# A change to a kernel

A Trainium2 kernel in raw Bass. Each change is traced through the code before it is run; then its result is given, and at the end why.

## The inputs

From the reference program:

~~~python
kernel_name = 'mk_decoder_preln_d2_seqx_r8_d6f03a'
~~~

The reference program's inputs, by name, type and shape:

~~~text
x: float32 [32, 56, 128]
ctx_1024: float32 [32, 1500, 128]
L0_attn_Wq: float32 [128, 128]
L0_attn_Wk: float32 [128, 128]
L0_attn_Wv: float32 [128, 128]
L0_attn_rel_table: float32 [255, 16]
L0_attn_gamma: float32 [128]
L0_attn_beta: float32 [128]
L0_xattn_Wq: float32 [128, 1024]
L0_xattn_bq: float32 [1024]
L0_xattn_Wk: float32 [128, 1024]
L0_xattn_bk: float32 [1024]
L0_xattn_Wv: float32 [128, 1024]
L0_xattn_bv: float32 [1024]
L0_xattn_Wo: float32 [1024, 128]
L0_xattn_bo: float32 [128]
L0_ffn_Wg: float32 [128, 8]
L0_ffn_W1: float32 [8, 128, 512]
L0_ffn_b1: float32 [8, 512]
L0_ffn_W2: float32 [8, 512, 128]
L0_ffn_b2: float32 [8, 128]
L1_attn_k1: float32 [16, 128]
L1_attn_k2: float32 [16, 128]
L1_attn_k3: float32 [16, 128]
L1_attn_a1: float32 [16, 64, 1]
L1_attn_a2: float32 [16, 64, 1]
L1_attn_b1: float32 [16, 64, 1]
L1_attn_b2: float32 [16, 64, 1]
L1_attn_c: float32 [16, 64, 1]
L1_attn_value_weight: float32 [16, 128, 64]
L1_attn_output_weight: float32 [16, 128, 64]
L1_xattn_Wq: float32 [128, 128]
L1_xattn_Wk: float32 [128, 128]
L1_xattn_Wv: float32 [128, 128]
L1_xattn_Wo: float32 [128, 128]
L1_ffn_shared_gate: float32 [256, 128]
L1_ffn_shared_up: float32 [256, 128]
L1_ffn_shared_down: float32 [128, 256]
L1_ffn_gate_w: float32 [8, 128, 256]
L1_ffn_up_w: float32 [8, 128, 256]
L1_ffn_down_w: float32 [8, 256, 128]
L1_ffn_router_w: float32 [8, 128]
L1_ffn_routing_bias: float32 [8]
~~~

## The kernel

This version passes the check below. Parts that the changes do not touch are left out, as marked.

~~~python
import numpy as np
import concourse.bass as bass
from contextlib import ExitStack
from concourse import mybir
ALU = mybir.AluOpType
ACT = mybir.ActivationFunctionType
F32 = mybir.dt.float32
BF16 = mybir.dt.bfloat16
F16 = mybir.dt.float16
I32 = mybir.dt.int32
U32 = mybir.dt.uint32
AX = mybir.AxisListType.X
B, S, D, H = 32, 56, 128, 16
NT = 16
# ... lines 15 to 29 left out
    def wait_ge(self, sem, n):
        if self.had.get(id(sem), 0) < n:
            self.had[id(sem)] = n
            self.e.wait_ge(sem, n)
class Signal:
    def __init__(self, sem, base, step):
        self.sem, self.base, self.step = sem, base, step
# ... lines 37 to 44 left out
def decoder(nc, a, out):
    with ExitStack() as ctx:
# ... lines 47 to 49 left out
        def signal(name, total, step=1, over=None):
            name = over or name
            if name not in sems:
                sems[name] = [ctx.enter_context(nc.semaphore(name)), 0]
            s = Signal(sems[name][0], sems[name][1], step)
            sems[name][1] += total * step
            return s
        ps = ctx.enter_context(nc.psum_tensor("ps", [128, 8, 512], F32))
        XR = sb("XR", [128, NT, D])
        ident = sb("ident", [128, 128])
# ... lines 60 to 71 left out
        def mem(n, dt=F32):
            w = n if dt == F32 else (n + 1) // 2
            place["used"] += w
            assert place["used"] <= ARENA_WORDS, place["used"]
            o = place["used"] - w if place["low"] else ARENA_WORDS - place["used"]
            v = ARENA[:, o:o + w]
            return v if dt == F32 else v.bitcast(dt)
# ... lines 79 to 113 left out
        def ln_turn(e, w, k, t, bk, free):
# ... lines 115 to 118 left out
            e.transpose(ps[:, bk, 0:128], ln_row(k, t)[0], ident[:, :]).then_inc(ln(TURN, k, t)[0], 1)
            free[bk] = ln(OUT, k, t)
        def ln_copy(e, w, k, t, bk):
            w.wait_ge(*ln(TURN, k, t))
            e.copy(XT[k % 2][:, 128 * t:128 * t + 128], ps[:, bk, 0:128]).then_inc(ln(OUT, k, t)[0], 1)
# ... lines 124 to 129 left out
        def final_pe(e, w, k, t, free, banks=(7, 7)):
# ... lines 131 to 139 left out
        free = [None] * 8
        tabled, p2_exp = signal("tabled", 1), signal("p2_exp", 1)
        def first_sp(e, w):
            xv = a["x"].rearrange("(t h) s d -> h s t d", h=2)
            for n in range(4):
                sl = slice(4 * n, 4 * n + 4)
# ... lines 146 to 148 left out
                if n == 0:
                    e.dma_start(ident[:, :], a["c_ident"]).then_inc(id_in.sem, 16)
# ... lines 151 to 154 left out
        def l0_attn():
# ... lines 156 to 179 left out
            doubled, v_mm, v_cp = signal("doubled", 8), signal("v_mm", 8), signal("v_cp", 8)
# ... lines 181 to 193 left out
            def load(e, w):
                for n, dst in (("Wq", wq), ("Wk", wk), ("Wv", wv)):
                    e.dma_start(dst, a["L0_attn_" + n]).then_inc(w_in.sem, 16)
                for n, dst in (("gamma", gam), ("beta", bet)):
                    e.dma_start(dst, a["L0_attn_" + n].rearrange("(o d) -> o d", o=1).broadcast_to([128, 128])) \
# ... lines 199 to 202 left out
                for ap, f, lo, hi in rel_parts:
                    src = bass.AP(rt.tensor, (6 - ap) * 16 + 56 * (lo - 16 * ap), [[56, hi - lo], [112, 8], [1, 56]])
                    e.dma_start(relb[lo - 56 * f:hi - 56 * f, :, f, :], src).then_inc(rel_in.sem, 16)
            def prep_pool(e, w):
                e.memset(bT[0:112, :, :], 0.0).then_inc(bias_zero.sem, 1)
            def pe(e, w):
                def scores(t):
# ... lines 210 to 214 left out
                    for r in range(2):
                        rows = slice(64 * r, 64 * r + 64)
                        for b in range(2):
                            c = 64 * (2 * t + b)
                            m = e.matmul(ps[64 * b:64 * b + 64, b0 + r, 0:448], qT[rows, c:c + 64],
                                         Km[rows, t % 2, b].rearrange("p h k -> p (h k)"), start=True, stop=True)
                    m.then_inc(scored.sem, 1)
                    free[b0] = free[b0 + 1] = shifted(t + 1)
                def project(n):
                    w.wait_ge(*w_in(3))
                    w.wait_ge(*ln_out(0, 4 * n + 3))
                    sl = slice(512 * n, 512 * n + 512)
# ... lines 227 to 231 left out
                    for v in (2 * n, 2 * n + 1):
# ... lines 233 to 239 left out
                        m.then_inc(v_mm.sem, 1)
                        free[bk] = v_cp(v + 1)
                for n in range(5):
# ... lines 243 to 245 left out
                    if n == 4:
                        w.wait_ge(*rel_in(len(rel_parts)))
                        for half in range(2):
                            bk = 2 + half
                            w.wait_ge(*free[bk])
                            for i in range(4):
                                m = e.transpose(ps[0:112, bk, 56 * i:56 * i + 56],
                                                relb[0:56, 4 * half + i].rearrange("p f k -> p (f k)"), ident[0:56, 0:56])
# ... lines 254 to 258 left out
                for t in range(NT + 5):
                    if t + 1 < NT:
                        scores(t + 1)
                    if t == 1:
                        w.wait_ge(*v_cp(8))
# ... lines 264 to 273 left out
                    if 0 <= u < NT:
                        w.wait_ge(*exped(u + 1))
                        for q in range(2):
                            bk = at["P", u, q]
                            w.wait_ge(*free[bk])
                            for k in range(4):
                                pr = 4 * q + k
                                m = e.transpose(ps[0:112, bk, 128 * k:128 * k + 128],
                                                E[:, u % 3, 2 * pr:2 * pr + 2, :].rearrange("p h k -> p (h k)"), ident[:, :])
# ... lines 283 to 300 left out
            def dve(e, w):
                for n in range(6):
# ... lines 303 to 313 left out
                    if n >= 2:
                        w.wait_ge(*par_in(1))
                        for v in (2 * n - 4, 2 * n - 3):
                            w.wait_ge(*v_mm(v + 1))
                            e.tensor_tensor(Vb[0:112, 4 * v:4 * v + 4, :, 0:16],
                                            ps[0:112, 4 + v % 4, :].rearrange("p (b c n) -> p b c n", b=4, c=8),
                                            pm[0:112].rearrange("p (c n) -> p c n", c=8).unsqueeze(1)
                                            .broadcast_to([112, 4, 8, 16]), ALU.mult).then_inc(v_cp.sem, 1)
# ... lines 322 to 370 left out
            def act(e, w):
                for n in range(5):
# ... lines 373 to 375 left out
                    if n:
                        b0 = 2
                        sl = slice(512 * n - 512, 512 * n)
                        w.wait_ge(*q_mm(n))
                        e.copy(qT[:, sl], ps[:, b0, :]).then_inc(q_cp.sem, 1)
                        w.wait_ge(*k_mm(n))
                        e.copy(kT[:, sl], ps[:, b0 + 1, :]).then_inc(k_cp.sem, 1)
                for t in range(NT + 5):
                    if t == 1:
                        for g in range(4):
                            w.wait_ge(*base_mm(g + 1))
                            e.copy(base[:, :, 2 * g:2 * g + 2, :].rearrange("p t c n -> p c t n"),
                                   ps[:, 4 + g, :].rearrange("p (c t n) -> p c t n", c=2, t=NT)).then_inc(base_cp.sem, 1)
                    u = t - 1
                    if 0 <= u < NT:
                        for q in range(2):
# ... lines 392 to 394 left out
                            e.copy(PT[0:112, u % 2, 4 * q:4 * q + 4, :],
# ... lines 396 to 403 left out
            def pool(e, w):
# ... lines 405 to 412 left out
                for n in range(5):
# ... lines 414 to 416 left out
                    if n:
                        for v in (2 * n - 2, 2 * n - 1):
                            w.wait_ge(*ln_out(0, 2 * v + 1))
                            if v >= 2:
                                w.wait_ge(*v_mm(v - 1))
# ... lines 422 to 450 left out
        def l0_xattn():
# ... lines 452 to 480 left out
            v_mm, v_cp = signal("v_mm", B), signal("v_cp", B)
# ... lines 482 to 486 left out
            def load(e, w):
                for dst, src in loads:
                    e.dma_start(dst, src).then_inc(xw_in.sem, 16)
# ... lines 490 to 492 left out
            def prep_dve(e, w):
# ... lines 494 to 496 left out
                e.tensor_copy(idb, ident[:, :]).then_inc(consts.sem, 1)
                e.tensor_copy(bvr, bv.unsqueeze(2).broadcast_to([128, 8, 128])).then_inc(bv_wide.sem, 1)
            def pe_queries(e, w, j):
                p, hf = divmod(j, 2)
                x = xT[:, 256 * p:256 * p + 256].rearrange("p (b s) -> p b s", s=64)[:, :, 0:56]
                w.wait_ge(*ln_out(1, 2 * p + 1))
                for c in range(4):
                    w.wait_ge(*free[Q_BANK + c // 2])
                    m = e.matmul(ps[:, Q_BANK + c // 2, 224 * (c % 2):224 * (c % 2) + 224],
                                 wq[:, 128 * (4 * hf + c):128 * (4 * hf + c) + 128], x, start=True, stop=True)
                m.then_inc(q_mm.sem, 1)
                free[Q_BANK] = free[Q_BANK + 1] = q_cp(j + 1)
            def pe_keys(e, w, j):
                p, hf = divmod(j, 2)
                for c in range(4):
                    w.wait_ge(*free[K_BANK + c // 2])
                    m = e.matmul(ps[:, K_BANK + c // 2, 224 * (c % 2):224 * (c % 2) + 224],
                                 wk[:, 128 * (4 * hf + c):128 * (4 * hf + c) + 128], ck[:, 4 * p:4 * p + 4, :], start=True, stop=True)
                m.then_inc(k_mm.sem, 1)
                free[K_BANK] = free[K_BANK + 1] = k_cp(j + 1)
            def pe_values(e, w, t):
                wr = wv.rearrange("p (c r d) -> p r c d", c=8, r=2)
                for b in range(2):
# ... lines 520 to 523 left out
                    m.then_inc(v_mm.sem, 1)
                    free[V_BANK + b] = v_cp(2 * t + b + 1)
# ... lines 526 to 538 left out
            def pe(e, w):
                queries, keys, values = (lambda t, f=f: f(e, w, t) for f in (pe_queries, pe_keys, pe_values))
                def scores(t):
# ... lines 542 to 548 left out
                    for c in range(8):
                        i = (pair + c // 4) % 3
                        for b in range(2):
                            n = 56 * (2 * (t % 2) + b)
                            for r in range(2):
                                rows = slice(64 * r, 64 * r + 64)
                                m = e.matmul(ps[64 * b:64 * b + 56, r ^ b, 56 * c:56 * c + 56], qT[rows, i, c % 4, n:n + 56],
                                             kT[rows, i, c % 4, n:n + 56], start=False, stop=True, skip_group_check=True)
                    m.then_inc(scored.sem, 1)
                    free[0] = free[1] = shifted(t + 1)
                def turn(t):
                    w.wait_ge(*divided(t + 1))
                    for g in range(2):
                        w.wait_ge(*free[T_BANK + g])
                        for k in range(4):
                            m = e.transpose(ps[:, T_BANK + g, 128 * k:128 * k + 128],
                                            E[:, t % 3, 4 * g + k].rearrange("p r k -> p (r k)"), ident[:, :])
                        m.then_inc(turned.sem, 1)
                        free[T_BANK + g] = p_cp(2 * t + g + 1)
                def apply(t):
                    w.wait_ge(*v_cp(2 * t + 2))
# ... lines 570 to 610 left out
            def dve_half(e, w, j, dst, bank, bias, mm, cp):
# ... lines 612 to 614 left out
                e.tensor_tensor(dst[:, j % 3].rearrange("p (g c) n -> p g c n", g=2),
# ... lines 616 to 661 left out
            def act_values(e, w, t):
                if t >= 2:
                    w.wait_ge(*applied(t - 1))
                for b in range(2):
                    w.wait_ge(*v_mm(2 * t + b + 1))
                    e.copy(V[0:120, t % 2, b, :], ps[0:120, V_BANK + b, :]).then_inc(v_cp.sem, 1)
            def front_act(e, w):
                act_values(e, w, 0)
                w.wait_ge(*xb_mm(1))
                e.copy(xb, ps[:, 0, 0:128]).then_inc(xb_cp.sem, 1)
            def act(e, w):
                early = stages[2].parts["early_act"]
                for t in range(NT + 1):
                    if 1 <= t <= NT:
                        for g in range(2):
# ... lines 677 to 679 left out
                            e.copy(PT[:, 4 * g:4 * g + 4, :], ps[:, T_BANK + g, :].rearrange("p (k n) -> p k n", k=4)) \
# ... lines 681 to 686 left out
                    if 1 <= t <= NT:
                        for b in range(2):
# ... lines 689 to 691 left out
                            e.copy(CT[:, :, 64 * b:64 * b + 64], ps[:, C_BANK + b, :].rearrange("p (c n) -> p c n", c=8)) \
# ... lines 693 to 698 left out
            def pool(e, w):
# ... lines 700 to 703 left out
                for t in range(NT + 1):
# ... lines 705 to 724 left out
                    if t + 1 < NT:
                        w.wait_ge(*v_mm(2 * t + 4))
# ... lines 727 to 734 left out
        def l0_ffn():
# ... lines 736 to 759 left out
            tri = mem(128)
# ... lines 761 to 782 left out
            loads += [(rec[:, :, 1024:1028], a[p + "b1"].rearrange("e f c -> f e c")),
                      (rec[:, :, 1028:1156], a[p + "b2"].unsqueeze(0).broadcast_to([128, 8, 128])),
                      (rev, a["c_rev"]), (val, a["c_valid"]), (tri, a["c_tristrict"]), (pad[0], a["c_pad0"]), (pad[1], a["c_pad1"]),
# ... lines 786 to 795 left out
            scattered = [signal("scattered%d" % c, 2 * (b - a), 16) for c, (a, b) in enumerate(SPLIT)]
            xs_in = [signal("xs_in%d" % d, 2, 16, over=o) for d, o in enumerate(("rel_in", "xw_in", "id_in"))]
            x_turn, x_cp, w_cp = signal("x_turn", len(groups), over="doubled"), signal("x_cp", len(groups), over="base_cp"), signal("w_cp", NI)
            up_mm, gated, down_mm, y_cp = (signal(n, c) for n, c in (("up_mm", NI), ("gated", 4 * NI), ("down_mm", NI), ("y_cp", NI)))
            y_out = [signal("y_out%d" % r, (NI + 7 - r) // 8, 16, over=o) for r, o in
                     enumerate(("x_in0", "x_in1", "x_in2", "x_in3", "w_in", "gb_in", "head_in", "par_in"))]
# ... lines 802 to 806 left out
            def load(e, w):
                for dst, src in loads:
                    e.dma_start(dst, src).then_inc(f0_in.sem, 16)
# ... lines 810 to 814 left out
            def load_slots(e, w, c):
                w.wait_ge(*scattered[c](2 * (SPLIT[c][1] - SPLIT[c][0])))
                w.wait_ge(*tabled(1))
                for d, (lo, hi) in enumerate(parts_of[c]):
# ... lines 819 to 822 left out
            def early_sp(e, w):
                q = "L1_attn_"
                row = lambda n: a[q + n].rearrange("(o n) -> o n", o=1).broadcast_to([128, 1024])
                for dst, n in ((rowA[:, 0:1024], "a1"), (rowA[:, 1024:], "a2"), (rowB[:, 0:1024], "b1"), (rowB[:, 1024:], "b2"),
                               (rowC, "c")):
                    e.dma_start(dst, row(n)).then_inc(rows_in.sem, 16)
# ... lines 829 to 869 left out
            def turn_slots(e, w, g):
# ... lines 871 to 874 left out
                for i in range(n):
                    m = e.transpose(ps[:, bk, 128 * i:128 * i + 128], XSB[:, k + i], ident[:, :])
# ... lines 877 to 1111 left out
            def early_dve(e, w, t, at):
# ... lines 1113 to 1118 left out
                if t == 1:
                    w.wait_ge(*f0_in(len(loads)))
                    e.tensor_copy(trib, tri).then_inc(tri_cast.sem, 1)
# ... lines 1122 to 1148 left out
            def copy_slots(e, w, g):
# ... lines 1150 to 1155 left out
                e.copy(XST[:, g % 3, 0:128 * n], ps[:, bk, 0:128 * n]).then_inc(x_cp.sem, 1)
            def hide(e, w, i):
                w.wait_ge(*up_mm(i + 1))
                if i >= 2:
                    w.wait_ge(*down_mm(i - 1))
                for c in range(4):
                    e.activation(hT[:, i % 2, c, :], ps[:, i % 2, 128 * c:128 * c + 128], ACT.Gelu,
                                 bias=WT[:, i % NW, 1024 + c:1025 + c], scale=1.0).then_inc(gated.sem, 1)
            def gate(e, w, c):
                lo, hi = SPLIT[c]
                w.wait_ge(*sel(NSEL * c + 3))
                e.activation(G[:, lo:hi], G[:, lo:hi], ACT.Exp, bias=0.0, scale=1.0).then_inc(gate_exp.sem, 1)
            def early_act(e, w, t, at):
                if at == "exped" and t == 11:
                    gate(e, w, 0)
                if at == "last" and t == 7:
                    w.wait_ge(*angle(6))
                    e.activation(rowB, rowB, ACT.Sin, bias=0.0, scale=1.0).then_inc(sine.sem, 1)
                if at == "last" and t == 10:
                    w.wait_ge(*angle(8))
                    e.activation(PP[:, 16:32], PP[:, 16:32], ACT.Exp, bias=0.0, scale=1.0).then_inc(p2_exp.sem, 1)
                if at == "last" and t == NT - 1:
                    copy_slots(e, w, 0)
                    copy_slots(e, w, 1)
                    hide(e, w, 0)
                if at == "exped" and t == NT:
                    hide(e, w, 1)
            def act(e, w):
                for i in range(2, NI + 1):
                    if i < NI:
                        hide(e, w, i)
                    for g in turned_at(i):
                        copy_slots(e, w, g)
                    if i == 2:
                        ln_copy(e, w, 2, NT - 1, 5)
                    if i == 4:
                        gate(e, w, 1)
                    if i in norm_at:
                        w.wait_ge(*routed(2))
                        ln_copy(e, w, 3, norm_at[i], 5)
                stages[3].parts["front_act"](e, w)
            def scatter(e, w, c, n):
                lo, hi = SPLIT[c]
                t, k = divmod(n, 2)
                w.wait_ge(*blank_in(4))
                w.wait_ge(*ln(NX, 2, lo + t))
                w.wait_ge(*sel(NSEL * c + 26))
                e.indirect_dma_start(XS[c], bass.IndirectOffsetOnAxis(IDX[:, lo + t, k:k + 1], 0), XN[:, lo + t, :], None) \
                    .then_inc(scattered[c].sem, 16)
            def gather(e, w, t):
                c, j = divmod(t, 8)
                w.wait_ge(*blank_in(4))
                w.wait_ge(*routed(2))
                for mark in chunk_out(c):
                    w.wait_ge(*mark)
                if c:
                    w.wait_ge(*combined(t - 8))
                for k in range(2):
                    e.indirect_dma_start(xT[:, 256 * j + 128 * k:256 * j + 128 * k + 128], None, YS[c],
                                         bass.IndirectOffsetOnAxis(IDX[:, t, k:k + 1], 0)).then_inc(gathered[j].sem, 16)
            def early_pool(e, w, t, place):
                n = 5 * (t - 12) + place
                if t >= 12 and n < 16:
                    scatter(e, w, 0, n)
            def pool(e, w):
                for n in range(16):
                    scatter(e, w, 1, n)
                for j in range(10):
                    if j >= 2:
                        ln_power(e, w, 3, j - 2)
                    if j < 8:
                        gather(e, w, j)
            return Stage(load=load, prep_pool=prep_pool, early_sp=early_sp, early_pe=early_pe, early_dve=early_dve, early_act=early_act,
                         early_pool=early_pool, sp=sp, pe=pe, dve=dve, act=act, pool=pool, gather=gather, combine=combine,
                         combined=combined, late=lambda: [g(4) for g in gathered], words=place["used"],
                         end=lambda: [y_cp(NI), down_mm(NI), gated(4 * NI), kept(11), w_cp(NI)] + chunk_out(1))
        def l1_attn():
            vw = mem(1024)
            ow = mem(1024).rearrange("p (c n) -> p c n", c=8)
            k3 = mem(48)
            tri = mem(128)
            P1, P2 = PP[:, 0:16], PP[:, 16:32]
# ... lines 1238 to 1247 stand in the diff
                     (tri, a["c_tri"])]
            a1_in = signal("a1_in", len(loads), 16)
# ... lines 1250 to 1255 stand in the diff
            h16 = lambda v: v.rearrange("p (h k) -> p h k", h=16)
            wide = lambda v: v.unsqueeze(2).broadcast_to([128, 16, 64])
            def load(e, w):
                for dst, src in loads:
                    e.dma_start(dst, src).then_inc(a1_in.sem, 16)
            Z_BANK, X_BANK = 2, 7
            F_AT = ((3, 0), (2, 128))
            def factors(e, w, t):
                g, i = divmod(t, 8)
                bk, o = F_AT[g]
                w.wait_ge(*ln_out(3, t))
                if i == 0 and free[bk]:
                    w.wait_ge(*free[bk])
                m = e.matmul(ps[:, bk, o + 48 * i:o + 48 * i + 48], xT[:, 128 * t:128 * t + 128], k3, start=True, stop=True)
                if i == 7:
                    m.then_inc(z_mm.sem, 1)
                    free[bk] = z_step(3 * g + 2)
            def project(e, w, t):
                lhs = xT[:, 128 * t:128 * t + 128]
                w.wait_ge(*ln_out(3, t))
                for bk in range(2):
                    if free[bk]:
# ... lines 1278 to 1284 stand in the diff
                zg = z[:, 8 * g:8 * g + 8]
                w.wait_ge(*tabled(1))
                w.wait_ge(*z_mm(g + 1))
                e.tensor_tensor(zg[:, :, 0:16], zs[:, :, 0:16], P1.unsqueeze(1).broadcast_to([128, 8, 16]), ALU.add) \
                    .then_inc(z_step.sem, 1)
                e.tensor_scalar(zg[:, :, 16:48], zs[:, :, 16:48], 20.0, -20.0, ALU.min, ALU.max).then_inc(z_step.sem, 1)
                w.wait_ge(*z_step(3 * g + 1))
                e.tensor_scalar(zg[:, :, 0:16], zg[:, :, 0:16], 20.0, -20.0, ALU.min, ALU.max).then_inc(z_step.sem, 1)
            def exponent(e, w, g):
                w.wait_ge(*z_step(3 * g + 3))
                e.activation(z[:, 8 * g:8 * g + 8], z[:, 8 * g:8 * g + 8], ACT.Exp, bias=0.0, scale=1.0).then_inc(z_exp.sem, 1)
            def values_out(e, w, t):
                if t >= 2:
# ... lines 1298 to 1304 stand in the diff
                diag, more = zg[:, :, 16:32], zg[:, :, 32:48]
                s = 6 * g
                w.wait_ge(*z_exp(g + 1))
                w.wait_ge(*p2_exp(1))
                e.tensor_tensor(more, more, P2.unsqueeze(1).broadcast_to([128, 8, 16]), ALU.mult).then_inc(d_step.sem, 1)
                w.wait_ge(*d_step(s + 1))
                w.wait_ge(*runz_mm(g + 1))
                e.tensor_tensor(dg, ps[:, Z_BANK, 0:128].rearrange("p (t n) -> p t n", t=8), more, ALU.mult) \
                    .then_inc(d_step.sem, 1)
                w.wait_ge(*d_step(s + 2))
                e.tensor_tensor(dg, dg, diag, ALU.add).then_inc(d_step.sem, 1)
                w.wait_ge(*d_step(s + 3))
                e.reciprocal(dg, dg).then_inc(d_step.sem, 1)
                w.wait_ge(*d_step(s + 4))
                e.tensor_tensor(diag, diag, dg, ALU.mult).then_inc(d_step.sem, 1)
                e.tensor_tensor(more, more, dg, ALU.mult).then_inc(d_step.sem, 1)
            def front_pe(e, w):
                w.wait_ge(*a1_in(len(loads)))
                for t in range(8):
                    factors(e, w, t)
# ... lines 1325 to 1333 stand in the diff
                    w.wait_ge(*z_exp(g + 1))
                    e.matmul(ps[:, Z_BANK, 0:128], tri, z[:, 8 * g:8 * g + 8, 0:16], start=True, stop=True) \
                        .then_inc(runz_mm.sem, 1)
                    free[Z_BANK] = d_step(6 * g + 2)
                def running(t):
# ... lines 1339 to 1355 stand in the diff
                    w.wait_ge(*free[X_BANK])
                    for c in range(8):
                        w.wait_ge(*o_cp(2 * t + c // 4 + 1))
                        m = e.matmul(ps[:, X_BANK, 0:128], OT[:, t % 2, c, :], ow[:, c, :], start=(c == 0), stop=(c == 7))
                    m.then_inc(projected.sem, 1)
                    free[X_BANK] = joined(t + 1)
                run_factors(0)
                for t in range(1, NT + 4):
                    if t < NT:
                        project(e, w, t)
                    if t <= NT:
                        running(t - 1)
                    if t == 7:
                        run_factors(1)
                    for u in LATE_NORM.get(t - 2, ()):
                        ln_turn(e, w, 3, u, Z_BANK, free)
                    stages[4].parts["early_pe"](e, w, t)
                    if t >= 4:
                        ln_turn(e, w, 4, t - 4, X_BANK, free)
                    if 2 <= t <= NT + 1:
                        turn(t - 2)
                    if 3 <= t <= NT + 2:
                        output(t - 3)
                    if t == 6:
                        for i in range(8, NT):
                            factors(e, w, i)
            LATE_GATHER = {0: (8, 9, 10), 1: (11, 12), 2: (13, 14), 3: (15,)}
            LATE_NORM = {1: (8, 9), 2: (10, 11), 3: (12, 13), 4: (14, 15)}
            def dve(e, w):
                for t in range(NT + 4):
                    if t >= 4:
                        ln_scale(e, w, 4, t - 4)
                    if t < NT:
                        if t >= 2:
# ... lines 1390 to 1396 stand in the diff
                    if 0 <= u < NT:
# ... lines 1398 to 1406 stand in the diff
                    u = t - 3
                    if 0 <= u < NT:
                        w.wait_ge(*projected(u + 1))
                        e.tensor_tensor(XR[:, u, :], ps[:, X_BANK, 0:128], XR[:, u, :], ALU.add).then_inc(joined.sem, 1)
                        w.wait_ge(*joined(u + 1))
                        ln_stats(e, w, 4, u)
                    for u in LATE_NORM.get(t - 1, ()):
                        ln_scale(e, w, 3, u)
                    for u in LATE_NORM.get(t, ()):
                        stages[2].parts["combine"](e, w, u)
                        ln_stats(e, w, 3, u)
                    stages[4].parts["early_dve"](e, w, t)
                    if t == 6:
                        clip(e, w, 1)
                    if t == 7:
                        denominators(e, w, 1)
            def act(e, w):
# ... lines 1424 to 1429 stand in the diff
                        ln_copy(e, w, 3, u, Z_BANK)
                    stages[4].parts["early_act"](e, w, t, ("keys", "values"))
                    if t >= 4:
                        w.wait_ge(*stages[2].parts["combined"](8 + (t - 4) // 2))
                        ln_copy(e, w, 4, t - 4, X_BANK)
                    u = t - 2
                    if 0 <= u < NT:
                        if u >= 2:
                            w.wait_ge(*projected(u - 1))
                        for hf in range(2):
                            w.wait_ge(*turned(2 * u + hf + 1))
                            e.copy(OT[:, u % 2, 4 * hf:4 * hf + 4, :], ps[:, 5 + hf, :].rearrange("p (c n) -> p c n", c=4)) \
                                .then_inc(o_cp.sem, 1)
                    stages[4].parts["early_act"](e, w, t, ("high",))
            def pool(e, w):
                between = stages[4].parts["between"]
                for mark in stages[2].parts["end"]():
                    w.wait_ge(*mark)
                for t in range(NT + 3):
                    late = LATE_GATHER.get(t, ())
                    for u in late[:2] if t == 0 else ():
                        stages[2].parts["gather"](e, w, u)
                    for u in LATE_NORM.get(t - 1, ()):
                        ln_power(e, w, 3, u)
# ... lines 1454 to 1464 stand in the diff
                    if t >= 3:
                        ln_power(e, w, 4, t - 3)
                        between.append(ln(INV, 4, t - 3))
                    if t < 4:
                        stages[4].parts["chore_pool"](e, w, t)
                    stages[4].parts["early_pool"](e, w, t, ("sine", "low"))
            def sp(e, w):
                stages[4].parts["early_sp"](e, w)
            return Stage(load=load, words=place["used"], front_pe=front_pe, front_dve=front_dve, front_act=front_act, sp=sp, pe=pe, dve=dve, act=act, pool=pool,
                         end=lambda: ln_done(4))
        def l1_xattn():
            hm, wo = mem(2), mem(128)
            cq, sq = mem(64), mem(64)
            keys = place["used"]
            slots = lambda n: mem(n * 4 * SK, BF16).rearrange("p (i g k) -> p i g k", i=n, g=4)
            values_of = lambda n: mem(n * NK * 136).rearrange("p (i t g n) -> p i t g n", i=n, t=NK, g=8)
            KSa, Va = slots(3), values_of(2)
            spare = place["used"]
            T0, T1 = (mem(n * 500).rearrange("p (i k) -> p i k", i=n) for n in (2, 3))
            T2 = mem(500)
            Kh, Kl = mem(SK, BF16), mem(SK, BF16)
            Q = XT[1]
            QS = mem(4 * TP, BF16).rearrange("p (g n) -> p g n", g=4)
            Qt = mem(512)
            Qh, Ql = mem(TP, BF16), mem(TP, BF16)
            spare = spare, place["used"]
            passing = stages[2].parts["words"] - SK
            assert place["used"] <= passing
            place["used"] = passing
            C = [mem(SK) for _ in range(3)]
            C = [C[1], C[2], C[0]]
            wq, wqr, wk, wv = (mem(128) for _ in range(4))
            cos, sin = mem(SK), mem(SK)
            tables_end = place["used"]
            assert place["used"] <= ARENA_WORDS - stages[3].parts["words"]
            KSb, Vb = slots(1), values_of(1)
            KS = [KSa[:, 0], KSa[:, 1], KSa[:, 2], KSb[:, 0]]
            V = [Va[:, 0], Va[:, 1], Vb[:, 0]]
            Q0 = mem(3 * 448, BF16).rearrange("p (i g j s) -> p i g j s", i=3, g=4, j=2)
            Q1 = mem(2 * 448, BF16).rearrange("p (i n) -> p i n", i=2)
            NP_ = 4
            Pb = mem(NP_ * 896).rearrange("p (i n) -> p i n", i=NP_)
            mxp = mem(2 * 8 * 3).rearrange("p (i e c) -> p i e c", i=2, e=8)
            mx8 = mem(8)
            MS = mem(4 * 128, BF16).rearrange("p (g n) -> p g n", g=4)
            identb = mem(112, BF16)
            Om = mem(224)
            R = mem(16).rearrange("p (u j c) -> p u j c", u=2, j=2)
            Y = mem(128)
            YT = mem(2 * 128).rearrange("p (i n) -> p i n", i=2)
            xT = XT[0]
            p = "L1_xattn_"
            tables = [(wk, a[p + "WkT"]), (wv, a[p + "WvT"]), (wq, a[p + "WqT"]), (wqr, a[p + "WqRT"])]
            tables += [(v[:, 500 * ch:500 * ch + 500], a[n][:, 500 * ch:500 * ch + 500])
                       for ch in range(3) for v, n in ((cos, "c_cos"), (sin, "c_sin"))]
            loads = [(wo, a[p + "WoT"]), (hm, a["c_own"]), (cq, a["c_cosq"]), (sq, a["c_sinq"])]
            ones = lambda dst, r: (dst[r:r + 16].rearrange("p i g k -> p (i g k)"), a["c_ones"][:, 0:dst.shape[1] * 4 * SK])
            loads += [x for r in (48, 112) for x in (ones(KSa, r), (QS[r:r + 16].rearrange("p g n -> p (g n)"), a["c_zero"]))]
            c0_in, c1_in, c2_in = signal("c0_in", len(tables), 16), signal("c1_in", len(loads), 16), signal("c2_in", 2, 16)
            qs_in = [signal("qs_in%d" % i, 6, 16) for i in range(2)]
            ctx_in = [signal("ctx_in%d" % i, 3 * ((B + 2 - i) // 3), 16) for i in range(3)]
            ks_in = [signal("ks_in%d" % i, 6 * (B // 4), 16) for i in range(4)]
            ctx_of = lambda b: ctx_in[b % 3](3 * (b // 3) + 3)
            ks_of = lambda b: ks_in[b % 4](6 * (b // 4) + 6)
            kd_in = [signal("kd_in%d" % i, B, 16) for i in range(2)]
            kd_of = lambda b: kd_in[b % 2](2 * (b // 2) + 2)
            qd_in = signal("qd_in", 4, 16)
            KD = nc.dram_tensor("key_parts", [2, 2, 128, SK], BF16, kind="Internal").ap()
            QD = nc.dram_tensor("query_parts", [2, 128, TP], BF16, kind="Internal").ap()
            blank, v_one = signal("blank", 4), signal("v_one", 6)
            q_mm, q_step, q_split = signal("q_mm", 4), signal("q_step", 12), signal("q_split", 8)
            k_mm = signal("k_mm", 3 * B)
            k_cp, k_cos, k_sum, k_hi, k_lo = (signal("k_" + n, 3 * B) for n in ("cp", "cos", "sum", "hi", "lo"))
            k_sin = signal("k_sin", 6 * B)
            masked = signal("masked", B)
            v_mm, v_cp = signal("xv_mm", 3 * B), signal("xv_cp", 3 * B)
            peak_mm, peaked = signal("peak_mm", 12 * B), signal("peaked", 12 * B)
            shift_step, shift_t, q_full = signal("shift_step", 3 * B), signal("shift_t", B), signal("q_full", B)
            scored, exped = signal("scored", 2 * NK * B), signal("exped", 2 * NK * B)
            applied, owned = signal("applied", NK * B), signal("owned", B)
            o_mm, o_rc, o_div, o_t, o_cp = (signal("o_" + n, B) for n in ("mm", "rc", "div", "t", "cp"))
            projected, joined = signal("projected", NT), signal("joined", NT)
            def side(b):
# ... lines 1548 to 1610 left out
                if b == B - 4:
                    f[0].append(("exp", 0))
                    f[1].append(("choose", "chances"))
                    for i, part in enumerate(("first", "earliest", "others", "second", "next", "picks")):
# ... lines 1615 to 1713 left out
            def fetch(e, b, ch):
                sl = slice(500 * ch, 500 * ch + 500)
                e.dma_start(C[b % 3][:, sl], a["ctxT"][b][:, sl]).then_inc(ctx_in[b % 3].sem, 16)
            def load(e, w):
# ... lines 1718 to 1721 left out
                for dst, src in loads:
                    e.dma_start(dst, src).then_inc(c1_in.sem, 16)
# ... lines 1724 to 1728 left out
            def stack(e, dst, parts, i, landed):
                u, k = divmod(i, 3)
                r = 64 * u + 16 * k
                e.dma_start(dst[r:r + 16], parts[k].rearrange("(i u g) n -> u i g n", u=2, g=4)[u]).then_inc(landed.sem, 16)
            def write_query(e, w, part):
                sl = slice(512 * part, 512 + 1536 * part)
                for k, src in enumerate((Qh, Ql)):
                    w.wait_ge(*q_split(6 * part + k + 1))
                    e.dma_start(QD[k][:, sl], src[:, sl]).then_inc(qd_in.sem, 16)
            def stack_query(e, w, part):
                sl = slice(512 * part, 512 + 1536 * part)
# ... lines 1740 to 1748 left out
            def sp_step(e, w, step):
# ... lines 1750 to 1770 left out
                elif kind == "fetch":
                    w.wait_ge(*k_mm(3 * b - 6))
                    w.wait_ge(*v_mm(3 * b - 6))
                    fetch(e, b, step[2])
                elif kind == "weights":
                    w.wait_ge(*q_step(12))
                    w.wait_ge(*k_mm(3 * B))
                    w.wait_ge(*v_mm(3 * B))
# ... lines 1779 to 1790 left out
            def sp(e, w):
                for r in (48, 112):
                    dst, src = ones(KSb, r)
                    e.dma_start(dst, src).then_inc(c2_in.sem, 16)
# ... lines 1795 to 1802 left out
            def pe_step(e, w, step):
                kind, b = step[:2]
                b1 = at.get(step)
                if kind == "query":
                    n = step[1]
                    sl = slice(512 * n, 512 * n + 512)
# ... lines 1809 to 1821 left out
                elif kind == "values":
# ... lines 1823 to 1829 left out
                    m.then_inc(v_mm.sem, 1)
                    free[b1] = v_cp(3 * b + q + 1)
                elif kind == "peak":
# ... lines 1833 to 1839 left out
                    for h in range(2):
                        r = slice(64 * h, 64 * h + 64)
# ... lines 1842 to 1853 left out
                elif kind == "score":
# ... lines 1855 to 1862 left out
                    for g in range(4):
                        for h in range(2):
                            r = slice(64 * h, 64 * h + 64)
# ... lines 1866 to 1870 left out
                elif kind == "apply":
# ... lines 1872 to 1875 left out
                    w.wait_ge(*v_cp(3 * b + kt // 4 + 1))
# ... lines 1877 to 1886 left out
                elif kind == "fold":
                    w.wait_ge(*owned(b + 1))
                    w.wait_ge(*free[b1])
                    for i in range(4):
                        m = e.transpose(ps[0:56, b1, 128 * i:128 * i + 128], Om[:, 56 * i:56 * i + 56], ident[:, :])
                    m.then_inc(o_mm.sem, 1)
                    free[b1] = o_div(b + 1)
                elif kind == "turn":
                    w.wait_ge(*free[b1])
                    w.wait_ge(*o_div(b + 1))
                    e.transpose(ps[:, b1, 0:56], Y[0:56, :], ident[0:56, 0:56]).then_inc(o_t.sem, 1)
# ... lines 1898 to 1916 left out
            def dve_step(e, w, step):
                kind, b = step[:2]
                b1 = at.get(step)
                if kind == "query":
                    n = step[1]
                    sl = slice(512 * n, 512 * n + 512)
# ... lines 1923 to 1936 left out
                elif kind == "clear":
# ... lines 1938 to 1940 left out
                    e.tensor_copy(identb, ident[:, 0:112]).then_inc(blank.sem, 1)
# ... lines 1942 to 2000 left out
            def act_step(e, w, step):
                kind, b = step[:2]
                b1 = at.get(step)
                if kind == "keys":
# ... lines 2005 to 2009 left out
                    e.copy(T0[:, n % 2, :], ps[:, b1, 0:500]).then_inc(k_cp.sem, 1)
                elif kind == "high":
# ... lines 2012 to 2015 left out
                    e.copy(Kh[:, 500 * ch:500 * ch + 500], T1[:, (3 * b + ch) % 3, :]).then_inc(k_hi.sem, 1)
                elif kind == "values":
# ... lines 2018 to 2021 left out
                    w.wait_ge(*v_mm(3 * b + q + 1))
                    e.copy(V[b % 3][:, 4 * q:4 * q + 4, :, 0:16],
                           ps[:, b1, :].rearrange("p (k g n) -> p k g n", k=4, g=8)).then_inc(v_cp.sem, 1)
# ... lines 2025 to 2033 left out
                elif kind == "halve":
# ... lines 2035 to 2037 left out
                    e.copy(MS[0:112].rearrange("p g (t r) -> p g t r", t=2)[:, :, :, 48],
                           mx8[0:112, :].rearrange("p (g t) -> p g t", g=4)).then_inc(shift_step.sem, 1)
                elif kind == "own":
# ... lines 2041 to 2043 left out
                    e.copy(Om, ps[:, 3, 0:224]).then_inc(owned.sem, 1)
                elif kind == "turn":
# ... lines 2046 to 2049 left out
                    e.copy(YT[:, t % 2, 64 * (b % 2):64 * (b % 2) + 56], ps[:, b1, 0:56]).then_inc(o_cp.sem, 1)
# ... lines 2051 to 2063 left out
            def pool_step(e, w, step):
                kind, b = step[:2]
                if kind in ("blend", "sine"):
                    ch = step[2]
                    n = 3 * b + ch
                    sl = slice(500 * ch, 500 * ch + 500)
# ... lines 2070 to 2084 left out
                elif kind == "low":
                    ch = step[2]
                    sl = slice(500 * ch, 500 * ch + 500)
# ... lines 2088 to 2123 left out
        def l1_ffn():
# ... lines 2125 to 2133 left out
            tri = mem(128)
# ... lines 2135 to 2173 left out
            consts = [(wr, a[p + "router_wT"]),
                      (rb, a[p + "routing_bias"].rearrange("(o n) -> o n", o=1).broadcast_to([128, 8])),
                      (rev, a["c_rev"]), (val, a["c_valid"]), (tri, a["c_tristrict"]), (pad, a["c_pad2"]),
# ... lines 2177 to 2189 left out
            xs_in = [signal("xs_in%d" % d, 1, 16, over=o) for d, o in enumerate(("rel_in", "xw_in", "id_in"))]
# ... lines 2191 to 2193 left out
            y_out = [signal("y_out%d" % r, (N1 + 7 - r) // 8, 16, over=o) for r, o in
                     enumerate(("x_in0", "x_in1", "x_in2", "x_in3", "w_in", "gb_in", "head_in", "par_in"))]
# ... lines 2196 to 2214 left out
            def load_consts(e, w):
                for dst, src in consts:
                    e.dma_start(dst, src).then_inc(consts_in.sem, 16)
                e.dma_start(XS, a["c_blank"][0:128 * N1 + LAST_PADS]).then_inc(blank_in.sem, 16)
                e.dma_start(YS[128 * N1:], a["c_blank"][0:LAST_PADS]).then_inc(blank_in.sem, 16)
            def load_weights(e, w):
                for dst, src in loads:
                    e.dma_start(dst, src).then_inc(weights_in.sem, 16)
            def load_slots(e, w):
                w.wait_ge(*scattered(2 * T))
                for d, (k, n) in enumerate(parts_of):
# ... lines 2226 to 2266 left out
            def turn_slots(e, w, g):
# ... lines 2268 to 2271 left out
                for i in range(n):
                    m = e.transpose(ps[:, bk, 128 * i:128 * i + 128], XSB[:, k + i], ident[:, :])
# ... lines 2274 to 2359 left out
            def copy_counts(e, w, bk):
                w.wait_ge(*counted(1))
                e.copy(CNT, ps[:, bk, 0:16 * T + 16].rearrange("p (t n) -> p t n", n=16)).then_inc(pick.sem, 1)
# ... lines 2363 to 2425 left out
            def halve(e, w, n, src, m4, m2, dst, op):
                w.wait_ge(*pick(n))
                e.tensor_tensor(m4, src[:, :, 0:4], src[:, :, 4:8], op).then_inc(pick.sem, 1)
# ... lines 2429 to 2431 left out
                e.tensor_tensor(dst, m2[:, :, 0], m2[:, :, 1], op).then_inc(pick.sem, 1)
# ... lines 2433 to 2515 left out
            def step_dve(e, w, step, bk):
                if step[0] == "cast":
                    w.wait_ge(*consts_in(len(consts)))
                    e.tensor_copy(trib, tri).then_inc(tri_cast.sem, 1)
# ... lines 2520 to 2582 left out
            def copy_slots(e, w, g):
# ... lines 2584 to 2588 left out
                e.copy(XST[:, g % 3, 0:128 * n], ps[:, turn_bank(g), 0:128 * n]).then_inc(x_cp.sem, 1)
# ... lines 2590 to 2594 left out
            def result(e, w, i):
# ... lines 2596 to 2598 left out
                e.copy(Y[:, i % 8], ps[:, 6 + i % 2, 0:128]).then_inc(y_cp.sem, 1)
# ... lines 2600 to 2674 left out
        for k, f in enumerate((l0_attn, l0_xattn, l0_ffn, l1_attn, l1_xattn, l1_ffn)):
            place.update(used=0, low=k % 2 == 0 or k == 5)
            stages.append(f())
        def program(engine, e, w):
            for k, s in enumerate(stages):
# ... lines 2680 to 2713 left out
def constants():
# ... lines 2715 to 2741 left out
    for i, (n, (lo, hi)) in enumerate(zip(SLOTS, SPLIT)):
# ... lines 2743 to 2800 left out
~~~

## The check

Each version is built for the chip and then run in the instruction-level simulator with its race detector on. The run must end, and the outputs must be finite and agree with the reference within bounds. A version can fail by a data race, a semaphore race, a deadlock, NaN or inf, wrong values, a read of memory that it has not written, or a refusal by the build. The simulator fills memory that was never written with NaN and refuses most reads of bytes that still belong to an earlier tile.

## Change 1, to the kernel above

~~~diff
--- before.py
+++ after.py
@@ -1238,10 +1238,11 @@
             spare = mem(4 * 1024).rearrange("p (i n) -> p i n", i=4)
             z = mem(NT * 48).rearrange("p (t n) -> p t n", t=NT)
             U, O = spare[:, 0:2], spare[:, 2:4]
-            Vs = mem(2 * 1024).rearrange("p (i n) -> p i n", i=2)
+            Vs = mem(5 * 512).rearrange("p (s n) -> p s n", s=5)
             O2 = mem(1024)
             den = mem(256).rearrange("p (t n) -> p t n", t=NT)
             OT = mem(2 * 1024).rearrange("p (i c n) -> p i c n", i=2, c=8)
+            swap = mem(128)
             xT = XT[1]
             p = "L1_attn_"
             loads = [(vw, a[p + "value_weight"]), (ow, a[p + "output_weight"]), (k3, a[p + "k123"]),
@@ -1250,6 +1251,8 @@
             z_mm, v_mm, z_step, z_exp, v_cp, u_mul = (signal(n, c) for n, c in (("z_mm", 2), ("v_mm", 16), ("z_step", 6),
                                                                              ("z_exp", 2), ("v_cp", 16), ("u_mul", 16)))
             runz_mm = signal("runz_mm", 2)
+            swap_set, crossed = signal("swap_set", 2), signal("crossed", 12)
+            v_other = signal("v_other", 16)
             run_mm, d_step, o_mul, o2_mul, o_add = (signal(n, c) for n, c in (("run_mm", 16), ("d_step", 12), ("o_mul", 16),
                                                                          ("o2_mul", 16), ("o_add", 16)))
             turned, o_cp, projected, joined = signal("turned", 32), signal("o_cp", 32), signal("projected", 16), signal("joined", 16)
@@ -1278,7 +1281,7 @@
                         w.wait_ge(*free[bk])
                     m = e.matmul(ps[:, bk, :], lhs, vw[:, 512 * bk:512 * bk + 512], start=True, stop=True)
                 m.then_inc(v_mm.sem, 1)
-                free[0] = free[1] = v_cp(t + 1)
+                free[0], free[1] = v_cp(t + 1), v_other(t + 1)
             def clip(e, w, g):
                 bk, o = F_AT[g]
                 zs = ps[:, bk, o:o + 384].rearrange("p (t k) -> p t k", t=8)
@@ -1298,7 +1301,14 @@
                     w.wait_ge(*u_mul(t - 1))
                     w.wait_ge(*o2_mul(t - 1))
                 w.wait_ge(*v_mm(t + 1))
-                e.copy(Vs[:, t % 2].rearrange("p (b n) -> p b n", b=2), ps[:, 0:2, :]).then_inc(v_cp.sem, 1)
+                e.copy(Vs[:, t % 2:t % 2 + 4:3], ps[:, 0:2, :]).then_inc(v_cp.sem, 1)
+            def other_out(e, w, t):
+                if t:
+                    w.wait_ge(*o2_mul(t))
+                w.wait_ge(*v_mm(t + 1))
+                for r in range(2):
+                    m = e.copy(Vs[64 * r:64 * r + 64, 2], ps[64 - 64 * r:128 - 64 * r, 1, :])
+                m.then_inc(v_other.sem, 1)
             def denominators(e, w, g):
                 zg = z[:, 8 * g:8 * g + 8]
                 dg = den[:, 8 * g:8 * g + 8]
@@ -1325,9 +1335,22 @@
                 project(e, w, 0)
             def front_dve(e, w):
                 clip(e, w, 0)
+                for hf in range(2):
+                    e.tensor_copy(swap[:, 64 * hf:64 * hf + 64], ident[:, 64 - 64 * hf:128 - 64 * hf]).then_inc(swap_set.sem, 1)
+            def cross(e, w, g):
+                ts = slice(8 * g, 8 * g + 8)
+                diag, more, dg = z[:, ts, 16:32], z[:, ts, 32:48], den[:, ts]
+                w.wait_ge(*d_step(6 * g + 6))
+                for i, (dst, src) in enumerate(((dg, diag), (diag, more))):
+                    if i:
+                        w.wait_ge(*crossed(6 * g + 3))
+                    e.copy(dst[:, :, 0:8], src[:, :, 0:8]).then_inc(crossed.sem, 1)
+                    for r in range(2):
+                        e.copy(dst[64 * r:64 * r + 64, :, 8:16], src[64 - 64 * r:128 - 64 * r, :, 8:16]).then_inc(crossed.sem, 1)
             def front_act(e, w):
                 exponent(e, w, 0)
                 values_out(e, w, 0)
+                other_out(e, w, 0)
             def pe(e, w):
                 def run_factors(g):
                     w.wait_ge(*free[Z_BANK])
@@ -1339,17 +1362,22 @@
                     w.wait_ge(*u_mul(t + 1))
                     for hf in range(2):
                         w.wait_ge(*free[3 + hf])
-                        m = e.matmul(ps[:, 3 + hf, :], tri, U[:, t % 2, 512 * hf:512 * hf + 512], start=True, stop=True)
+                        for r in range(2):
+                            rows, o = slice(64 * r, 64 * r + 64), 64 * (r ^ hf)
+                            m = e.matmul(ps[o:o + 64, 3 + hf, :], tri[rows, rows], U[rows, t % 2, 512 * hf:512 * hf + 512],
+                                         start=True, stop=True)
                     m.then_inc(run_mm.sem, 1)
                     free[3] = free[4] = o_mul(t + 1)
                 def turn(t):
                     w.wait_ge(*o_add(t + 1))
+                    w.wait_ge(*swap_set(2))
                     for hf in range(2):
                         if free[5 + hf]:
                             w.wait_ge(*free[5 + hf])
                         for c in range(4):
                             k = 4 * hf + c
-                            m = e.transpose(ps[:, 5 + hf, 128 * c:128 * c + 128], O[:, t % 2, 128 * k:128 * k + 128], ident[:, :])
+                            m = e.transpose(ps[:, 5 + hf, 128 * c:128 * c + 128], O[:, t % 2, 128 * k:128 * k + 128],
+                                            swap if hf else ident[:, :])
                         m.then_inc(turned.sem, 1)
                         free[5 + hf] = o_cp(2 * t + hf + 1)
                 def output(t):
@@ -1390,7 +1418,8 @@
                             w.wait_ge(*run_mm(t - 1))
                         w.wait_ge(*v_cp(t + 1))
                         w.wait_ge(*z_exp(t // 8 + 1))
-                        e.tensor_tensor(h16(U[:, t % 2]), h16(Vs[:, t % 2]), wide(z[:, t, 0:16]), ALU.mult).then_inc(u_mul.sem, 1)
+                        e.tensor_tensor(U[:, t % 2].rearrange("p (s h k) -> p s h k", s=2, h=8), Vs[:, t % 2:t % 2 + 4:3].rearrange("p s (h k) -> p s h k", h=8),
+                                        z[:, t, 0:16].rearrange("p (s h) -> p s h", s=2).unsqueeze(3).broadcast_to([128, 2, 8, 64]), ALU.mult).then_inc(u_mul.sem, 1)
                     if t == 0:
                         denominators(e, w, 0)
                     u = t - 1
@@ -1398,9 +1427,9 @@
                         if u >= 2:
                             w.wait_ge(*turned(2 * u - 2))
                         w.wait_ge(*run_mm(u + 1))
-                        w.wait_ge(*d_step(6 * (u // 8) + 6))
+                        w.wait_ge(*crossed(6 * (u // 8) + 6))
                         e.tensor_tensor(h16(O[:, u % 2]), ps[:, 3:5, :].rearrange("p b (h k) -> p (b h) k", h=8),
-                                        wide(z[:, u, 32:48]), ALU.mult).then_inc(o_mul.sem, 1)
+                                        wide(z[:, u, 16:32]), ALU.mult).then_inc(o_mul.sem, 1)
                         w.wait_ge(*o_mul(u + 1))
                         w.wait_ge(*o2_mul(u + 1))
                         e.tensor_tensor(O[:, u % 2], O[:, u % 2], O2, ALU.add).then_inc(o_add.sem, 1)
@@ -1424,6 +1453,10 @@
                 for t in range(1, NT + 4):
                     if t < NT:
                         values_out(e, w, t)
+                    if t in (1, 8):
+                        cross(e, w, t // 8)
+                    if t < NT:
+                        other_out(e, w, t)
                     if t == 7:
                         exponent(e, w, 1)
                     for u in LATE_NORM.get(t - 2, ()):
@@ -1454,11 +1487,12 @@
                         between.append(ln(INV, 3, u))
                     stages[4].parts["early_pool"](e, w, t, ("total",))
                     if t < NT:
-                        w.wait_ge(*v_cp(t + 1))
-                        w.wait_ge(*d_step(6 * (t // 8) + 6))
+                        w.wait_ge(*v_other(t + 1))
+                        w.wait_ge(*crossed(6 * (t // 8) + 3))
                         if t:
                             w.wait_ge(*o_add(t))
-                        e.tensor_tensor(h16(O2), h16(Vs[:, t % 2]), wide(z[:, t, 16:32]), ALU.mult).then_inc(o2_mul.sem, 1)
+                        e.tensor_tensor(O2.rearrange("p (s h k) -> p s h k", s=2, h=8), Vs[:, t % 2:3:2 - t % 2].rearrange("p s (h k) -> p s h k", h=8),
+                                        den[:, t].rearrange("p (s h) -> p s h", s=2).unsqueeze(3).broadcast_to([128, 2, 8, 64]), ALU.mult).then_inc(o2_mul.sem, 1)
                         between.append(o2_mul(t + 1))
                     for u in late[2:] if t == 0 else late:
                         stages[2].parts["gather"](e, w, u)
~~~

### Trace

1. Hunks in order.
 - Memory: `Vs` goes from 2×1024 words to `mem(5 * 512)` (five slots), and `swap = mem(128)` is added.
 - Signals: `swap_set` 2, `crossed` 12, `v_other` 16.
 - `project`: bank 0 is released by `v_cp`, bank 1 by `v_other`.
 - `values_out`: the target becomes slots t%2 and t%2+3. New `other_out` copies bank 1 to slot 2 with the partition halves exchanged.
 - `front_dve`: builds `swap`. New `cross` rewrites `den` and z columns 16:32. `front_act` gains `other_out(0)`.
 - `running`: four 64-row matmuls into banks 3 and 4. `turn`: `swap` for hf=1, banks 5 and 6.
 - DVE `U` product, DVE `O` product, ACT loop, Pool `O2` product: new slots and waits.

2. Slots. `Vs[:, t % 2:t % 2 + 4:3]` gives 0,3 for even t (0:4:3) and 1,4 for odd t (1:5:3), ending exactly at 5. `Vs[:, t % 2:3:2 - t % 2]` gives 0,2 for even t and 1,2 for odd t. So U reads both banks straight, and O2 reads bank 0 straight plus bank 1 crossed. Each view has at most three free dims (slot, head, 64), which fits the three 3-D patterns the Trainium skill's DVE scalar-operand page gives tensor_tensor.

3. Space. Growth is 640 words, 2560 bytes. `assert place["used"] <= ARENA_WORDS - stages[3].parts["words"]` is fed by the larger stage, and ARENA_WORDS and several sizes are left out, so the total cannot be formed. If the assert holds, `swap`, the lowest buffer of this high stage, stays clear of stage 2: the stage-4 tables start at stage 2's words minus SK and run 5·SK + 512 words on. The count of semaphores, three more, cannot be formed either.

4. Is the algebra consistent? Partition 64h+s holds sequence h (`"(t h) s d -> h s t d"`, h=2), so the running sum must not mix halves, and `tri[rows, rows]` keeps each block. For hf=0 the outputs land at r0→0, r1→64. For hf=1 they land at r0→64, r1→0. Heads 8–15 are therefore crossed in bank 4, and all 128 partitions of both banks are written. The constant's values are left out, but two independent sequences require zero off-diagonal blocks.

5. The factor for bank 4 must be crossed too. `cross` does den←diag, then diag←more, with columns 0:8 straight and 8:16 exchanged by `src[64 - 64 * r:128 - 64 * r, :, 8:16]`. O multiplies by z 16:32 (now more), and O2 multiplies by den (now diag) with slot 2. Both terms of `o_add` hold heads 8–15 in the same crossed frame.

6. The turn. `swap[:, 0:64] = ident[:, 64:128]` and the reverse, so swap[k,n]=1 where k=n±64. The Trainium skill's TensorE page gives `out = in.T @ identity`, hence out[m,n]=in[n±64,m], which undoes the exchange. hf=1 covers k=4..7, columns 512..1023, which are heads 8–15. That page does not say that a permutation other than identity is refused. `swap_set(2)` is waited for before the first use, both writes increment, and `ident` is a long-standing load.

7. PSUM of `running`. Do two row tiles in one bank clash? Bank 3 takes row tile 0 in partitions 0–63 and row tile 64 in 64–127. The Trainium skill's PSUM page measures collision for different row tiles in one bank × quadrant; here the quadrants differ. It also quotes AWS that different row tiles may not access one bank at once, a residual doubt. The l0_xattn line `ps[64 * b:64 * b + 56, r ^ b, ...]` puts row tile r=0 in bank 0 low and r=1 in bank 0 high in succession, and that stage passes the check. `start=True` clears only the written quadrants, and each output covers its columns completely. Operand starts 0/64 match row and column tiles.

8. Bank release. PE writes bank 0 after v_cp(t+1), while ACT may still read bank 1; the banks differ. Bank 1's matmul comes after both waits, so both ACT readers are covered. After the last trip free[1] is v_other(16), later on ACT than v_cp(16).

9. `other_out` increments only on the second copy. The first, into partitions 0–63, must be finished too. ACT is strict FIFO per the Trainium skill, but step 9 needs completion order, which its ScalarE text does not spell out. Both copies are on the same queue, ACT's, so nothing lets the second overtake. The same point covers Pool's wait moving from `v_cp(t+1)` to `v_other(t+1)` while it still reads slot t%2: the straight copy is earlier on the same queue. This is the least firmly closed place.

10. Slot reuse. Slot 2: `other_out(t)` waits o2_mul(t), so Pool trip t−1 has read it. Trip 1 waits 1; trip 15 waits 15. Slots 0/1: values_out(t) waits u_mul(t−1) and o2_mul(t−1), the readers of trip t−2. Slots 3/4 have only the U reader.

11. `cross` counts. g=0: waits d_step(6), makes 1..3 on den, waits crossed(3), makes 4..6 on diag. g=1: d_step(12), 7..9, crossed(9), 10..12. Pool waits 3 or 9 and reads only den. DVE waits 6 or 12 before z 16:32. The wait on 3 settles reads of diag before diag is overwritten; d_step 6 settles DVE's use of den. Group 1 touches only tiles 8..15.

12. Deadlock at the start? ACT trip 1: values_out(1) needs v_mm(2), where PE waits v_cp(1) and v_other(1), both from `front_act`. cross(0) needs d_step(6) from DVE trip 0, which uses v_cp(1), z_exp(1), runz_mm(1) and p2_exp. other_out(1) needs o2_mul(1), which needs v_other(1) and crossed(3), issued just before on ACT. No cycle.

13. Middle. ACT trip 7 waits o2_mul(7), Pool trip 6, which needs o_add(6) from DVE trip 6 (u=5). That needs run_mm(6), PE trip 6, and o2_mul(6). PE's preceding turn and output work uses ACT trips up to 5. z_exp(2) follows on ACT trip 7, then PE run_factors(1), then DVE denominators(1) at the end of trip 7. ACT trip 8 passes values_out(8) and then cross(1) on d_step(12), needing nothing of its own later work. Pool trip 8 waits crossed(9). The wait on Pool is one trip tighter than before, yet always points at trip t−1. The early_pool lines are left out.

14. Last trips. t=15 runs `other_out(15)` with o2_mul(15); t≥16 skips it. v_other reaches 16, matching its total. The last `turn(15)` reads `swap` before output and joined(16), so `ln_done(4)` covers reuse.

15. Cross-partition copies: 64 lanes from start 64 to start 0 and back, on ACT, PSUM or SBUF source. The Trainium skill states no rule that input and output start alike, and starts 0 and 64 are quadrant starts. The DVE quadrant hang rule concerns two SBUF inputs, and both start at 0 in the U product.

16. Weighing. No certain fault appears. The riskiest new access is Pool's read of slots t%2 and 2 on `v_other(t + 1)` alone, closed by ACT's queue order, with slot 2's reuse closed by `w.wait_ge(*o2_mul(t))`. What remains open is arena space, the permutation as identity operand, and completion order. The forecast is a pass.

Verdict before the run: it passes the check (chance of passing: 80 in 100).

### Result

The version passed the check. It also gave the right result on a Trainium2 chip.

## Why change 1 passed

A near version deadlocked:

~~~text
DeadlockException: Deadlock detected!
simulate(): machine quiescent with 19 timeline(s) still parked — deadlock:
  core 0 I-16807: parked on SemWait { wait: SyncWait { sync_type: semaphore, id: 194, ant_name: Some("crossed"), wait_mode: sem_ge_imm, wait_value: Some(6), wait_reg: None }, receive_overhead_ns: 7 }
  core 0 I-20404: parked on SemWait { wait: SyncWait { sync_type: semaphore, id: 199, ant_name: Some("o2_mul"), wait_mode: sem_ge_imm, wait_value: Some(1), wait_reg: None }, receive_overhead_ns: 8 }
[cut]
~~~

From that version to this one:

~~~diff
--- before.py
+++ after.py
@@ -1303,6 +1303,8 @@
                 w.wait_ge(*v_mm(t + 1))
                 e.copy(Vs[:, t % 2:t % 2 + 4:3], ps[:, 0:2, :]).then_inc(v_cp.sem, 1)
+            def other_out(e, w, t):
                 if t:
                     w.wait_ge(*o2_mul(t))
+                w.wait_ge(*v_mm(t + 1))
                 for r in range(2):
                     m = e.copy(Vs[64 * r:64 * r + 64, 2], ps[64 - 64 * r:128 - 64 * r, 1, :])
@@ -1349,4 +1351,5 @@
                 exponent(e, w, 0)
                 values_out(e, w, 0)
+                other_out(e, w, 0)
             def pe(e, w):
                 def run_factors(g):
@@ -1453,4 +1456,6 @@
                     if t in (1, 8):
                         cross(e, w, t // 8)
+                    if t < NT:
+                        other_out(e, w, t)
                     if t == 7:
                         exponent(e, w, 1)
~~~

The delicate place is ACT's issue order in trip 1. `other_out(1)` waits for `o2_mul(1)`, which Pool produces in trip 0 after `w.wait_ge(*crossed(6 * (t // 8) + 3))`, that is `crossed` 3. Those increments come from `cross(e, w, 0)` on ACT itself. The version holds because `if t in (1, 8): cross(e, w, t // 8)` stands between `values_out` and `other_out`, so the increments are issued before ACT waits for Pool.

In the near version the exchanged copies and `if t: w.wait_ge(*o2_mul(t))` were part of `values_out`, ahead of `cross`. ACT then stopped on `o2_mul` at 1, Pool on `crossed` 3, and `cross` was never reached. The printed lines show one wait on `o2_mul` with value 1 and one on `crossed` with value 6. The latter is DVE's wait for u = 0. DVE's own `o2_mul(1)` wait comes after it, so the parked `o2_mul` wait is ACT's; the message names no engine, and Pool's line is cut.

The rule comes from the code: an engine's queue must not wait for a result that depends on increments issued later on that same queue. At trip 8 no such ring forms in the passing version, since `o2_mul(8)` needs `crossed` 3 and, through `o_add(7)`, `crossed` 6, both issued by `cross(e, w, 0)` in trip 1.

The trace in hindsight. The forecast was right. Step 12 decided it: it walks the ring ACT, Pool, ACT and closes it with `crossed(3)`, "issued just before on ACT", the order the near version lacked. The recount agrees: 640 words, three semaphores, six `crossed` increments per group, 16 on `v_other`. 

The result settles step 3's unseen arena and semaphore totals for the build. The correct output of the chip run answers step 6's permutation operand, step 15's half-exchanging copies and, for that run only, step 7's row tiles in one bank. Completion order in step 9 rested on queue order; one right run is no guarantee. Steps 4 and 13 rested partly on left-out lines. Step 16 named Pool's read as riskiest, though the trip 1 order was the nearer danger.

To carry over. When a wait for another engine's result is added to a queue, check whether that result depends on increments the same queue issues later, above all in the first trip, where work done only in some trips, such as `cross`, sits between per-trip calls.
